# Spreading the routed-row scatters of the main loop over several head groups on the GPSIMD queue

A Trainium2 kernel in raw Bass, reviewed for correctness before it was run.

## The reference

~~~python
import numpy as np
import jax
import jax.numpy as jnp
def _softmax(x, axis=-1):
    return jax.nn.softmax(x, axis=axis)
def _gelu(x):
    return jax.nn.gelu(x, approximate=True)
def _silu(x):
    return jax.nn.silu(x)
def _sigmoid(x):
    return jax.nn.sigmoid(x)
def _layernorm(x, axis=-1, eps=1e-05):
    m = jnp.mean(x, axis=axis, keepdims=True)
    v = jnp.var(x, axis=axis, keepdims=True)
    return (x - m) / jnp.sqrt(v + eps)
def _scatter_add(tgt, idx, src, axis=0):
    return tgt.at[idx].add(src)
def _segment_sum(src, seg, n):
    return jax.ops.segment_sum(src, seg, n)
kernel_name = 'mk_macaron_d1_jaxref_r8_9aa959'
def setup_inputs(seed: int=0):
    np.random.seed(seed)
    _w = jnp.asarray
    def _L0_attn_setup():
        import jax, jax.numpy as jnp
        import numpy as np
        D_MODEL = 128
        N_HEAD = 16
        N_KV_HEAD = 4
        HEAD_DIM = D_MODEL // N_HEAD
        N_GROUP = N_HEAD // N_KV_HEAD
        ROPE_BASE = 10000.0
        ROPE_DIM = HEAD_DIM
        def _rope_tables(seq_len, dtype):
            half = ROPE_DIM // 2
            inv_freq = 1.0 / ROPE_BASE ** (jnp.arange(0, half, dtype=jnp.float32) * 2.0 / ROPE_DIM)
            pos = jnp.arange(seq_len, dtype=jnp.float32)
            freqs = pos[:, None] * inv_freq[None, :]
            return (jnp.cos(freqs).astype(dtype), jnp.sin(freqs).astype(dtype))
        def _apply_rope(t):
            S = t.shape[2]
            cos, sin = _rope_tables(S, t.dtype)
            half = ROPE_DIM // 2
            t1 = t[..., :half]
            t2 = t[..., half:ROPE_DIM]
            rot = jnp.concatenate([t1 * cos - t2 * sin, t1 * sin + t2 * cos], axis=-1)
            if ROPE_DIM < t.shape[-1]:
                rot = jnp.concatenate([rot, t[..., ROPE_DIM:]], axis=-1)
            return rot
        key = jax.random.key(seed)
        ks = jax.random.split(key, 5)
        B, S = (1, 512)
        sd = 1.0 / np.sqrt(D_MODEL)
        x = jax.random.normal(ks[0], (B, S, D_MODEL), dtype=jnp.float32)
        w_q = jax.random.normal(ks[1], (D_MODEL, N_HEAD * HEAD_DIM), dtype=jnp.float32) * sd
        w_k = jax.random.normal(ks[2], (D_MODEL, N_KV_HEAD * HEAD_DIM), dtype=jnp.float32) * sd
        w_v = jax.random.normal(ks[3], (D_MODEL, N_KV_HEAD * HEAD_DIM), dtype=jnp.float32) * sd
        w_o = jax.random.normal(ks[4], (D_MODEL, D_MODEL), dtype=jnp.float32) * sd
        return {'x': x, 'w_q': w_q, 'w_k': w_k, 'w_v': w_v, 'w_o': w_o}
    _L0_attn_in = _L0_attn_setup()
    def _L0_ffn_setup():
        import jax, jax.numpy as jnp
        import numpy as np
        B, N, D, H, E = (4, 128, 128, 16, 8)
        DK = D // H
        HID = 4 * D
        EPS = 1e-05
        def _layernorm(x, w, b):
            m = jnp.mean(x, axis=-1, keepdims=True)
            v = jnp.mean(jnp.square(x - m), axis=-1, keepdims=True)
            return (x - m) * jax.lax.rsqrt(v + EPS) * w + b
        def _msa(x, w_qkv, w_proj):
            b, n, d = x.shape
            qkv = (x @ w_qkv).reshape(b, n, 3, H, DK)
            q = qkv[:, :, 0].transpose(0, 2, 1, 3)
            k = qkv[:, :, 1].transpose(0, 2, 1, 3)
            v = qkv[:, :, 2].transpose(0, 2, 1, 3)
            attn = jnp.einsum('bhnd,bhmd->bhnm', q, k) * (1.0 / np.sqrt(DK))
            attn = jax.nn.softmax(attn, axis=-1)
            y = jnp.einsum('bhnm,bhmd->bhnd', attn, v)
            y = y.transpose(0, 2, 1, 3).reshape(b, n, d)
            return y @ w_proj
        def _moe_mlp(x, gate_w, gate_b, w1, w2):
            b, n, d = x.shape
            xf = x.reshape(b * n, d)
            logits = xf @ gate_w + gate_b
            one_hot = jax.nn.one_hot(jnp.argmax(logits, axis=-1), E, dtype=xf.dtype)
            h = jax.nn.gelu(jnp.einsum('td,edh->teh', xf, w1), approximate=True)
            y = jnp.einsum('teh,ehd->ted', h, w2)
            out = jnp.einsum('te,ted->td', one_hot, y)
            return out.reshape(b, n, d)
        key = jax.random.key(seed)
        ks = jax.random.split(key, 8)
        s = 0.02
        return {'x': jax.random.normal(ks[0], (B, N, D), jnp.float32), 'ln1_w': jnp.ones((D,), jnp.float32), 'ln1_b': jnp.zeros((D,), jnp.float32), 'w_qkv': jax.random.normal(ks[1], (D, 3 * D), jnp.float32) * s, 'w_proj': jax.random.normal(ks[2], (D, D), jnp.float32) * s, 'ln2_w': jnp.ones((D,), jnp.float32), 'ln2_b': jnp.zeros((D,), jnp.float32), 'gate_w': jax.random.normal(ks[3], (D, E), jnp.float32) * s, 'gate_b': jnp.zeros((E,), jnp.float32), 'w1': jax.random.normal(ks[4], (E, D, HID), jnp.float32) * s, 'w2': jax.random.normal(ks[5], (E, HID, D), jnp.float32) * s}
    _L0_ffn_in = _L0_ffn_setup()
    _d = {'L0_attn_x': _L0_attn_in['x'], 'L0_attn_w_q': _L0_attn_in['w_q'], 'L0_attn_w_k': _L0_attn_in['w_k'], 'L0_attn_w_v': _L0_attn_in['w_v'], 'L0_attn_w_o': _L0_attn_in['w_o'], 'L0_ffn_ln1_w': _L0_ffn_in['ln1_w'], 'L0_ffn_ln1_b': _L0_ffn_in['ln1_b'], 'L0_ffn_w_qkv': _L0_ffn_in['w_qkv'], 'L0_ffn_w_proj': _L0_ffn_in['w_proj'], 'L0_ffn_ln2_w': _L0_ffn_in['ln2_w'], 'L0_ffn_ln2_b': _L0_ffn_in['ln2_b'], 'L0_ffn_gate_w': _L0_ffn_in['gate_w'], 'L0_ffn_gate_b': _L0_ffn_in['gate_b'], 'L0_ffn_w1': _L0_ffn_in['w1'], 'L0_ffn_w2': _L0_ffn_in['w2']}
    _x0 = _d['L0_attn_x']
    _d['L0_attn_x'] = jax.random.normal(jax.random.fold_in(jax.random.key(seed), 1), (8, 512, 128), dtype=_x0.dtype)
    del _x0
    return _d
def reference(L0_attn_x, L0_attn_w_q, L0_attn_w_k, L0_attn_w_v, L0_attn_w_o, L0_ffn_ln1_w, L0_ffn_ln1_b, L0_ffn_w_qkv, L0_ffn_w_proj, L0_ffn_ln2_w, L0_ffn_ln2_b, L0_ffn_gate_w, L0_ffn_gate_b, L0_ffn_w1, L0_ffn_w2):
    def _L0_attn_ref(x, w_q, w_k, w_v, w_o):
        import jax, jax.numpy as jnp
        import numpy as np
        D_MODEL = 128
        N_HEAD = 16
        N_KV_HEAD = 4
        HEAD_DIM = D_MODEL // N_HEAD
        N_GROUP = N_HEAD // N_KV_HEAD
        ROPE_BASE = 10000.0
        ROPE_DIM = HEAD_DIM
        def _rope_tables(seq_len, dtype):
            half = ROPE_DIM // 2
            inv_freq = 1.0 / ROPE_BASE ** (jnp.arange(0, half, dtype=jnp.float32) * 2.0 / ROPE_DIM)
            pos = jnp.arange(seq_len, dtype=jnp.float32)
            freqs = pos[:, None] * inv_freq[None, :]
            return (jnp.cos(freqs).astype(dtype), jnp.sin(freqs).astype(dtype))
        def _apply_rope(t):
            S = t.shape[2]
            cos, sin = _rope_tables(S, t.dtype)
            half = ROPE_DIM // 2
            t1 = t[..., :half]
            t2 = t[..., half:ROPE_DIM]
            rot = jnp.concatenate([t1 * cos - t2 * sin, t1 * sin + t2 * cos], axis=-1)
            if ROPE_DIM < t.shape[-1]:
                rot = jnp.concatenate([rot, t[..., ROPE_DIM:]], axis=-1)
            return rot
        B, S, _ = x.shape
        q = (x @ w_q).reshape(B, S, N_HEAD, HEAD_DIM).transpose(0, 2, 1, 3)
        k = (x @ w_k).reshape(B, S, N_KV_HEAD, HEAD_DIM).transpose(0, 2, 1, 3)
        v = (x @ w_v).reshape(B, S, N_KV_HEAD, HEAD_DIM).transpose(0, 2, 1, 3)
        q = _apply_rope(q)
        k = _apply_rope(k)
        k = jnp.repeat(k, N_GROUP, axis=1)
        v = jnp.repeat(v, N_GROUP, axis=1)
        scale = 1.0 / jnp.sqrt(jnp.asarray(HEAD_DIM, dtype=x.dtype))
        scores = jnp.einsum('bhqd,bhkd->bhqk', q, k) * scale
        attn = jax.nn.softmax(scores, axis=-1)
        out = jnp.einsum('bhqk,bhkd->bhqd', attn, v)
        out = out.transpose(0, 2, 1, 3).reshape(B, S, D_MODEL)
        return out @ w_o
    def _L0_ffn_ref(x, ln1_w, ln1_b, w_qkv, w_proj, ln2_w, ln2_b, gate_w, gate_b, w1, w2):
        import jax, jax.numpy as jnp
        import numpy as np
        B, N, D, H, E = (4, 128, 128, 16, 8)
        DK = D // H
        HID = 4 * D
        EPS = 1e-05
        def _layernorm(x, w, b):
            m = jnp.mean(x, axis=-1, keepdims=True)
            v = jnp.mean(jnp.square(x - m), axis=-1, keepdims=True)
            return (x - m) * jax.lax.rsqrt(v + EPS) * w + b
        def _msa(x, w_qkv, w_proj):
            b, n, d = x.shape
            qkv = (x @ w_qkv).reshape(b, n, 3, H, DK)
            q = qkv[:, :, 0].transpose(0, 2, 1, 3)
            k = qkv[:, :, 1].transpose(0, 2, 1, 3)
            v = qkv[:, :, 2].transpose(0, 2, 1, 3)
            attn = jnp.einsum('bhnd,bhmd->bhnm', q, k) * (1.0 / np.sqrt(DK))
            attn = jax.nn.softmax(attn, axis=-1)
            y = jnp.einsum('bhnm,bhmd->bhnd', attn, v)
            y = y.transpose(0, 2, 1, 3).reshape(b, n, d)
            return y @ w_proj
        def _moe_mlp(x, gate_w, gate_b, w1, w2):
            b, n, d = x.shape
            xf = x.reshape(b * n, d)
            logits = xf @ gate_w + gate_b
            one_hot = jax.nn.one_hot(jnp.argmax(logits, axis=-1), E, dtype=xf.dtype)
            h = jax.nn.gelu(jnp.einsum('td,edh->teh', xf, w1), approximate=True)
            y = jnp.einsum('teh,ehd->ted', h, w2)
            out = jnp.einsum('te,ted->td', one_hot, y)
            return out.reshape(b, n, d)
        x = x + _msa(_layernorm(x, ln1_w, ln1_b), w_qkv, w_proj)
        x = x + _moe_mlp(_layernorm(x, ln2_w, ln2_b), gate_w, gate_b, w1, w2)
        return x
    x = L0_attn_x
    x = x + 0.5 * _L0_ffn_ref(_layernorm(x, axis=-1), L0_ffn_ln1_w, L0_ffn_ln1_b, L0_ffn_w_qkv, L0_ffn_w_proj, L0_ffn_ln2_w, L0_ffn_ln2_b, L0_ffn_gate_w, L0_ffn_gate_b, L0_ffn_w1, L0_ffn_w2)
    x = x + _L0_attn_ref(_layernorm(x, axis=-1), L0_attn_w_q, L0_attn_w_k, L0_attn_w_v, L0_attn_w_o)
    x = x + 0.5 * _L0_ffn_ref(_layernorm(x, axis=-1), L0_ffn_ln1_w, L0_ffn_ln1_b, L0_ffn_w_qkv, L0_ffn_w_proj, L0_ffn_ln2_w, L0_ffn_ln2_b, L0_ffn_gate_w, L0_ffn_gate_b, L0_ffn_w1, L0_ffn_w2)
    return x
_drawn_inputs = setup_inputs
def setup_inputs(seed=0):
    import zlib
    import numpy as np
    out = dict(_drawn_inputs(seed))
    spreads = {'L0_ffn_ln1_w': (1.0, 0.6),
     'L0_ffn_ln1_b': (0.0, 0.8),
     'L0_ffn_ln2_w': (1.0, 0.6),
     'L0_ffn_ln2_b': (0.0, 2.0),
     'L0_ffn_gate_b': (0.0, 0.295)}
    factors = {'L0_ffn_w_qkv': 8.0, 'L0_ffn_w_proj': 8.0}
    for name, (base, spread) in spreads.items():
        noise = np.random.default_rng([zlib.crc32(name.encode()), seed]).standard_normal(out[name].shape)
        drawn = base * np.exp(spread * noise) if base else spread * noise
        out[name] = jnp.asarray(drawn.astype(out[name].dtype))
    for name, factor in factors.items():
        out[name] = (out[name] * factor).astype(out[name].dtype)
    return out
~~~

## The kernel before

This version passed the check below.

Parts that the change does not touch are left out, as marked.

~~~python
from collections import namedtuple
from contextlib import ExitStack
import numpy as np
import concourse.bass as bass
from concourse import mybir
F32 = mybir.dt.float32
F32R = mybir.dt.float32r
U32 = mybir.dt.uint32
ALU = mybir.AluOpType
ACT = mybir.ActivationFunctionType
AX = mybir.AxisListType
P = 128
B, S, D = 8, 512, 128
H, HD = 16, 8
QT = S // P
NT = B * QT
G, J = 4, 4
NG = B * G
KV = 4
E, HID = 8, 512
HT = HID // P
V1 = HD + 1
HALVES = 2
HT_ROWS = NT // HALVES
NBLK = HT_ROWS + E - 1
EPS = 1e-5
SCALE = float(1.0 / np.sqrt(HD))
MROW = 32
PAIRS = J // 2
KSLOT = PAIRS * S
TILE = 64
ROWS = 4 * HD
VCOLS = G * QT * J * V1
VSLOTS = 3
RING = 4
EXPS = 3
HALF = S // 2
AHEAD = 2
SLOTS = 5
EARLY = 2
RINGX = 8
WEIGHTS = 5
LOOK = 4
FIRST = ((-8, 0), (-8, 2), (-7, 0), (-7, 2), (-6, 0), (-6, 2))
SECOND = ((-4, 0), (-4, 2), (-3, 0), (-3, 2), (-2, 0), (-2, 2))
TAIL = ((1, ((0, 0), (0, 2))), (1, ((1, 0),)), (1, ((1, 2),)), (1, ((2, 0),)), (2, ((2, 2),)), (1, ((3, 0),)), (1, ((5, 0),)),
        (2, ((5, 2),)), (0, ((7, 0),)))
EARLY_AT = 4
W = D + 4
REGION = HT_ROWS * P + P
RANKS = QT * E + E
# ... lines 52 to 66 left out
def batches(eng, body):
    for b in range(B):
        body(b)
def cols(tile, start, n):
    return tile[:, bass.ds(start, n)]
class Core:
    pass
def sems(ctx, nc, tag, names):
    handles, fields, values = [], [], []
    for entry in names.split():
        name, _, n = entry.partition(":")
        new = [nc.alloc_semaphore(name=f"{tag}_{name}{i}") for i in range(int(n or 1))]
# ... lines 79 to 85 left out
    return namedtuple("Sems", fields)(*values)
def inverse_root(eng, link, c, value, out, done=None):
    half, odd = c.root[:, 0:QT], c.root[:, QT:2 * QT]
    link(eng.tensor_scalar(half, value, EPS, None, ALU.add))
    link(eng.tensor_tensor(out, half, c.minus_half[:, :], ALU.pow))
    link(eng.tensor_tensor(odd, out, out, ALU.mult))
# ... lines 92 to 109 left out
def setup(nc, c, a):
    with ExitStack() as ctx:
# ... lines 112 to 126 left out
        @block.gpsimd
        def _(pool):
            nc.gpsimd.memset(c.ident[:, :], 0.0)
            nc.gpsimd.memset(c.upper[:, :], 1.0)
# ... lines 131 to 134 left out
            nc.gpsimd.memset(c.empty[:, :, :], 0.0)
            nc.gpsimd.memset(c.rows[:, :, D:W], 0.0).then_inc(s.spread, 1)
            pool.wait_ge(s.spread, 1)
            nc.gpsimd.iota(c.rows[:, :, D].bitcast(U32), pattern=[[P, NT]], base=0, channel_multiplier=1)
            nc.gpsimd.iota(c.empty[:, :, D].bitcast(U32), pattern=[[P, 2 * E]], base=NT * P, channel_multiplier=1)
            nc.gpsimd.affine_select(out=c.ident[:, :], in_=c.ident[:, :], compare_op=ALU.not_equal, fill=1.0,
# ... lines 141 to 168 left out
def later_loads(c, a):
# ... lines 170 to 172 left out
    loads += [
        (c.sorted_x[(E + (E + 1) * half) * REGION:(E + (E + 1) * half) * REGION + E * P, :].rearrange("(u p) w -> p u w", p=P),
         c.empty[:, E:2 * E, :]) for half in range(HALVES)]
    loads += [
# ... lines 177 to 181 left out
def load_outputs(eng, c, b):
    eng.dma_start(c.rows[:, QT * b:QT * (b + 1), 0:D],
                  c.by_token[b * S:(b + 1) * S, :].rearrange("(t p) d -> p t d", p=P)).then_inc(c.x_loaded[b], 16)
Turn = namedtuple("Turn", "first end engine done")
CONSUMER = {"max": "dve", "rows": "dve", "out": "dve", "gate": "dve", "z": "act", "q": "act", "qs": "act", "k": "act",
            "ks": "act", "v": "act", "a": "act", "proj": "act", "n": "act", "rank": "act"}
BETWEEN = (((-4, 0),), ((-4, 2), (-3, 0), (-3, 2)), ((-2, 0),), ((-2, 2),))
class Plan:
    def __init__(self, kinds, ahead):
# ... lines 191 to 209 left out
        for n in range(self.last, self.last + 8):
            self.both(n)
    def ffn(self, b):
        return self.kinds[b]
    def has(self, b):
        return 0 <= b < len(self.kinds)
    def attended(self, n):
        f = len(self.kinds) - 1
        if n == self.last + 1:
            return f
        return (n - 7) // G if n % G == 3 and 0 <= (n - 7) // G < f else None
    def renormed(self, n):
        f = len(self.kinds) - 2
        if n == self.last + 2:
            return f
        g = (n - 9) // G
        return g if n % G == 1 and self.has(g) and g != f and self.ffn(g) else None
    def ranked(self, n):
        f = len(self.kinds) - 2
        if n == self.last + 3:
            return f
        return f + 1 if n == self.last + 7 else None
    def normed_again(self, n):
        f = len(self.kinds) - 1
        if n == self.last + 2:
            return f
        g = (n - 8) // G
        return g if n % G == 0 and 0 <= g < f and self.ffn(g) else None
    def put(self, names):
        for i, name in enumerate(names):
# ... lines 240 to 248 left out
    def slot(self, n, kt):
        names = []
        r = n % G
        if kt == 0 and self.ranked(n) is not None:
            names += [("rank", self.ranked(n))]
        if self.attended(n) is not None:
            names += [("a" if kt == 0 else "proj", self.attended(n))]
        if self.renormed(n) is not None:
            names += [("n" if kt == 0 else "gate", self.renormed(n))]
        if r == 0 and self.has((n + 8) // G):
            names += [("z" if kt == 0 else "q", (n + 8) // G)]
        if r == 1 and self.has((n + 7) // G) and not self.ffn((n + 7) // G):
            names += [("qs" if kt == 0 else "k", (n + 7) // G)]
        if r == 2 and self.has((n + 6) // G):
            b = (n + 6) // G
            names += [("v" if kt else "k" if self.ffn(b) else "ks", b)]
        return names
    def group(self, n, kt):
        names = []
        if kt == 0 and 1 <= n + 1 < self.last:
            names += [("rows", n + 1)]
        if kt == 2 and 1 <= n <= self.last:
            names += [("out", n - 1)]
# ... lines 272 to 278 left out
def stream(nc, c, ctx, a, label, kinds, past, blocks):
    plan = Plan(kinds, label > 0)
    turns, last = plan.turns, plan.last
    nb = len(kinds)
    first_ffn = kinds.index(True)
    gathers = label > 0
    if True:
        s = sems(ctx, nc, f"s{label}", "filled freed evacuated first max_hi split recip max_rows:5 q_loaded:5 k_loaded:5 "
                 "scores probs pv out_copied links dve_links first_stored:2 var_ready std_ready normed renormed stats:2 moments:2 added combined roped hi lo:2 "
                 "stored:2 choices onehot chosen located scattered:2 tabled table tails:2")
        ring, scp = c.bank[0:RING], c.bank[RING:RING + EXPS]
        outp = c.bank[7]
# ... lines 291 to 303 left out
        def outputs(f):
            return c.rows[:, f % B * QT:(f % B + 1) * QT, 0:D]
        def tokens(tile, b):
            return cols(tile, b % B * S, S)
        def parts(j):
            r = TILE * (j % 2)
# ... lines 310 to 330 left out
        def straight(eng, i, part):
            dst, done = ((c.Q, s.q_loaded[0]), (c.K, s.k_loaded[0]))[i]
            for tile in range(2):
                for copy in range(2):
                    r = TILE * tile + HD * (2 * part + copy if i == 0 else 2 * copy + part)
                    eng.dma_start(dst[r:r + HD, 0:KSLOT].bitcast(F32).rearrange("d (a n) -> d a n", a=PAIRS),
                                  (hi, lo)[part](0)[i][2 * HD * tile:2 * HD * (tile + 1), :]).then_inc(done, 16)
                    yield
        def combine_batch(eng, link, done, b):
            n, y, x = outputs(b), by_token(tokens(c.Y, b)), by_token(tokens(c.X, b))
            link(eng.tensor_tensor(n, n, y, ALU.add))
            link(eng.tensor_scalar(n, n, 0.5, None, ALU.mult))
            done(eng.tensor_tensor(x, x, n, ALU.add))
        def norm_batch(eng, link, b, root):
# ... lines 345 to 348 left out
            link(eng.tensor_tensor(n, x, each(mean), ALU.subtract))
            if plan.ffn(b):
                link(eng.tensor_tensor(y, n, each(r), ALU.mult))
                link(eng.tensor_tensor(both, r, r, ALU.mult))
# ... lines 353 to 363 left out
        def sum_experts(eng, link, out, x, temp):
# ... lines 365 to 367 left out
            link(eng.tensor_tensor(out, two[:, :, 0], two[:, :, 1], ALU.add))
        def half_of(f):
            return (f - first_ffn) // (B // HALVES)
        def tile_of(f):
            return QT * ((f - first_ffn) % (B // HALVES))
        def ends_half(f):
            return tile_of(f) + QT == HT_ROWS
        def ranks_at(i):
            return cols(c.rank, i % 2 * RANKS, RANKS)
        def count(eng, link, f):
            i = f - first_ffn
            eng.wait_ge(s.onehot, i + 1)
            wait(eng, s.chosen, i)
            onehot = cols(c.onehot, i % 2 * QT * E, QT * E)
            for t in range(QT):
                ins = eng.tensor_tensor(prior(c, half_of(f), tile_of(f) + t + 1), prior(c, half_of(f), tile_of(f) + t), onehot[:, t * E:(t + 1) * E], ALU.add)
                if t < QT - 1:
                    link(ins)
            ins.then_inc(s.chosen, 1)
            eng.wait_ge(s.chosen, i + 1)
        def locate(eng, link, f, temp):
            i = f - first_ffn
            released(eng, *(("gate", f + 1) if f < nb - 2 else ("rank", f)))
            place, total = temp[:, 40:40 + QT * E], temp[:, 72:72 + QT]
            onehot = cols(c.onehot, i % 2 * QT * E, QT * E)
            link(eng.tensor_tensor(te(place), te(ranks_at(i)[:, 0:QT * E]), outer(cols(c.first, half_of(f) * E, E), QT), ALU.add))
            link(eng.tensor_tensor(place, place, onehot, ALU.mult))
            sum_experts(eng, link, total, place, temp)
            eng.tensor_copy(c.pos[:, QT * i:QT * (i + 1)], total).then_inc(s.located, 1)
        def rotate_batch(eng, link, i, b):
            x = full(b)[i]
# ... lines 399 to 401 left out
        def whole_ready(eng, i, b):
            if plan.ffn(b):
                released(eng, "k" if i else "q", b)
            else:
                eng.wait_ge(s.hi, 2 * b + i + 1)
        def write_tails(eng, half, experts):
            eng.wait_ge(s.tabled, half + 1)
            for expert in experts:
                at = half * E + expert
                row = eng.value_load(c.tail_at[0:1, at:at + 1], min_val=0, max_val=HALVES * (E + 1) * REGION - P)
                eng.dma_start(c.sorted_x[bass.ds(row, P), :], c.empty[:, expert, :]).then_inc(s.tails[half], 16)
                yield
        def sync(sp):
            def clear_rows(g):
                sp.wait_ge(c.zeroed, 16)
                for tile in range(2):
                    r = TILE * tile + ROWS
                    sp.dma_start(c.Q[r:r + 2 * HD, g * KSLOT:(g + 1) * KSLOT].bitcast(F32), c.zero_rows).then_inc(s.q_loaded[g], 16)
            def load(n):
# ... lines 421 to 425 left out
                if n >= SLOTS or label:
                    clear_rows(g)
                for tile in range(2):
                    sp.dma_start(c.Q[TILE * tile:TILE * tile + ROWS, g * KSLOT:(g + 1) * KSLOT].bitcast(F32),
                                 c.q_scratch[n % NG, tile, :, :]).then_inc(s.q_loaded[g], 16)
                if n == 1 or n % G == 0:
                    stored(sp, 1, n // G + 1)
                for tile in range(2):
                    for copy in range(2):
                        r = TILE * tile + 2 * HD * copy
                        sp.dma_start(c.K[r:r + 2 * HD, g * KSLOT:(g + 1) * KSLOT].bitcast(F32),
                                     c.k_scratch[n % NG, tile, :, :]).then_inc(s.k_loaded[g], 16)
            def rows_of_max(n):
                g = n % SLOTS
                if n:
                    released(sp, "rows", n)
                else:
                    sp.wait_ge(s.first, 2)
                for tile in range(2):
                    r = TILE * tile + ROWS
                    sp.dma_start(c.Q[r:r + 2, g * KSLOT:(g + 1) * KSLOT].bitcast(F32).rearrange("i (a n) -> i a n", n=P),
                                 c.maxT[16 * tile:16 * tile + 16, n % 2 * P:(n % 2 + 1) * P].bitcast(F32))\
                        .then_inc(s.max_rows[g], 16)
            def opening():
# ... lines 450 to 480 left out
                        late_loads(sp, c, a)
                    if n == 0 and label == 1:
                        blocks.all_stored(sp, HALVES * NBLK)
                        for b in range(B // HALVES, B):
                            load_outputs(sp, c, b)
                    if n >= 1 and later:
                        dst, src = later.pop(0)
                        sp.dma_start(dst, src).then_inc(c.rest, 16)
                for g in range(SLOTS):
                    sp.wait_ge(s.max_rows[g], 32 * len(range(g, last, SLOTS)))
                if label == 0:
                    sp.wait_ge(c.rest, 16 * len(later_loads(c, a)))
            def routed(half):
                sp.wait_ge(s.tails[half], 16 * E)
                sp.wait_ge(s.scattered[half], 16 * HT_ROWS)
                sp.wait_ge(s.table, half + 1)
            def tail():
                for _ in write_tails(sp, 0, range(E)):
                    pass
                routed(0)
                yield from pause(NBLK)
                yield from write_tails(sp, 1, range(0, E, 2))
                routed(1)
            return opening, main, tail
        def gpsimd(pool):
            link = chain(pool, s.links)
            r = c.rstd[:, 0:QT]
            def combine_outputs(b):
                pool.wait_ge(c.x_loaded[b], 32)
                combine_batch(nc.gpsimd, link, lambda ins: ins.then_inc(s.combined, 1), b)
            def norm(b):
                pool.wait_ge(s.moments[0], b + 1)
                pool.wait_ge(s.normed, b)
                filled(pool, "z", b - 1)
                norm_batch(nc.gpsimd, link, b, lambda value, out: inverse_root(nc.gpsimd, link, c, value, out))
                pool.wait_ge(s.normed, b + 1)
            def norm_again(f):
                i = f - first_ffn
                pool.wait_ge(s.moments[1], i + 1)
                mean, var = c.moments[:, 1, :, 0], c.moments[:, 1, :, 1]
                y, n = by_token(tokens(c.Y, f)), outputs(f)
                inverse_root(pool, link, c, var, r)
                link(nc.gpsimd.tensor_tensor(n, y, each(mean), ALU.subtract))
                nc.gpsimd.tensor_tensor(n, n, each(r), ALU.mult).then_inc(s.renormed, 1)
                pool.wait_ge(s.renormed, i + 1)
            def scatter(f):
                i = f - first_ffn
                pool.wait_ge(s.located, i + 1)
                for t in range(QT * i, QT * (i + 1)):
                    nc.gpsimd.indirect_dma_start(
                        c.sorted_x[:, :], bass.IndirectOffsetOnAxis(ap=c.pos[:, t:t + 1], axis=0),
                        c.rows[:, t, :], None).then_inc(s.scattered[half_of(f)], 16)
            def scatter_slowly(f):
                i = f - first_ffn
                pool.wait_ge(s.located, i + 1)
                for t in range(QT * i, QT * (i + 1)):
                    nc.gpsimd.indirect_dma_start(
                        c.sorted_x[:, :], bass.IndirectOffsetOnAxis(ap=c.pos[:, t:t + 1], axis=0),
                        c.rows[:, t, :], None).then_inc(s.scattered[half_of(f)], 16)
                    yield
            def rotate(i, b):
                released(pool, "ks" if i else "qs", b)
                rotate_batch(nc.gpsimd, link, i, b)
            def low_part(i, b):
                whole_ready(pool, i, b)
                if not apart(b):
                    stored(pool, i, b)
                nc.gpsimd.tensor_tensor(lo(b)[i].bitcast(F32R), full(b)[i], hi(b)[i], ALU.subtract).then_inc(s.lo[i], 1)
                pool.wait_ge(s.lo[i], b + 1)
                for _ in store(pool, i, b, s.stored[i], (0, 1)):
                    pass
            def add(f):
                released(pool, "proj", f)
                res = tokens(c.Y if plan.ffn(f) else c.X, f)
                nc.gpsimd.tensor_tensor(res, res, c.added[:, :], ALU.add).then_inc(s.added, 1)
                pool.wait_ge(s.added, f + 1)
            def root_early(b):
                pool.wait_ge(s.moments[0], b + 1)
                wait(pool, s.normed, b)
                inverse_root(pool, link, c, c.moments[:, 0, :, 1], r, lambda ins: ins.then_inc(s.std_ready, 1))
                pool.wait_ge(s.std_ready, b + 1)
            def opening():
                if label == 0:
                    nc.gpsimd.memset(c.K[:, :].bitcast(F32), -1.0).then_inc(c.k_clear, 1)
                    nc.gpsimd.memset(c.V[:, :], 1.0).then_inc(c.v_clear, 1)
                else:
                    yield from pause(EARLY_AT + 2)
                    root_early(0)
                    yield from pause(4)
                    root_early(1)
                    yield
                    combine_outputs(EARLY)
                    yield from pause(5)
                    rotate(0, 1)
                    yield
                    low_part(0, 1)
                    rotate(1, 1)
                    yield from pause(2)
                    low_part(1, 1)
            def main():
                for n in range(-4, last):
                    k = n % G
                    if plan.normed_again(n) is not None:
                        norm_again(plan.normed_again(n))
                    if n == -3:
                        norm(EARLY)
                    if label and n < 0:
                        continue
                    if k == 1:
                        b = (n + 7) // G
                        if b and plan.has(b) and plan.ffn(b):
                            low_part(0, b)
                        elif b and plan.has(b):
                            rotate(0, b)
                        if gathers and EARLY < (n + 11) // G < B:
                            combine_outputs((n + 11) // G)
                        f = (n - 13) // G
                        if 0 <= f < nb - 3 and plan.ffn(f):
                            locate(nc.gpsimd, link, f, c.temp[0])
                            scatter(f)
                    if k == 2:
                        b = (n + 6) // G
                        if b and plan.has(b) and plan.ffn(b):
                            low_part(1, b)
                        elif b and plan.has(b):
                            low_part(0, b)
                            rotate(1, b)
                    if k == 3:
                        b = (n + 5) // G
                        if b and plan.has(b) and not plan.ffn(b):
                            low_part(1, b)
                        if (n + 9) // G > EARLY and plan.has((n + 9) // G):
                            norm((n + 9) // G)
                        f = (n - 11) // G
                        if 0 <= f < nb - 2 and plan.ffn(f):
                            count(nc.gpsimd, link, f)
                    if plan.attended(n) is not None:
                        add(plan.attended(n))
            def tail():
                for length, slots in TAIL:
                    for d, kt in slots:
                        if (d, kt) == (0, 2):
                            norm_again(nb - 2)
                        if (d, kt) == (1, 2):
                            add(nb - 1)
                        if (d, kt) == (2, 0):
                            norm_again(nb - 1)
                    if slots[0][0] < 2:
                        yield from pause(length)
                yield
                for f in range(nb - 3, nb):
                    yield from scatter_slowly(f)
            return opening, main, tail
        def tensor(pe):
            def bank_for(*name):
                t = turns[name]
                for u in range(t.first, t.end):
                    if u >= RING:
                        engine, done = plan.release[u - RING]
                        pe.wait_ge(s.freed if engine == "dve" else s.evacuated, done)
                return ring[t.first % RING]
            def fill(ins, *name):
                t = turns[name]
                ins.then_inc(s.filled, t.end - t.first)
            def max_score(n, qt, j):
                bank = bank_for("max", n, qt, j)
                fill(nc.tensor.matmul(bank, q4[parts(j), n % SLOTS, j // 2, qt * P:(qt + 1) * P],
                                      k4[parts(j), n % SLOTS, j // 2, :], start=True, stop=True), "max", n, qt, j)
            def turn_max(n):
                pe.wait_ge(s.split, n + 1)
                bank = bank_for("rows", n) if n else outp
                ins = nc.tensor.transpose(bank[0:32, 0:P], c.split[:, 32 * (n % 2):32 * (n % 2) + 32].bitcast(F32), c.ident[:, :])
                if n:
                    fill(ins, "rows", n)
                else:
                    ins.then_inc(s.first, 1)
            def score(n, kt, j):
                x = (n * QT + kt) * J + (j ^ 1)
                wait(pe, s.probs, x - EXPS + 1)
                nc.tensor.matmul(scp[x % EXPS][:, :], k4[parts(j), n % SLOTS, j // 2, kt * P:(kt + 1) * P],
                                 q4[parts(j), n % SLOTS, j // 2, :], start=True, stop=True).then_inc(s.scores, 1)
            def weigh(n, kt, half):
                if half == 0:
                    pe.wait_ge(s.probs, (n * QT + kt + 1) * J)
# ... lines 665 to 686 left out
            def project(kind, b):
                if kind in ("q", "k"):
                    w = c.wqk if plan.ffn(b) else c.wqk_mid
                else:
                    w = c.wqk_rot
# ... lines 692 to 695 left out
            def project_v(b):
                wv, nv = (c.wv_ffn, D) if plan.ffn(b) else (c.wv, KV * HD)
                bank = bank_for("v", b)
                released(pe, "z", b)
# ... lines 700 to 710 left out
            def project_out(f):
                bank = bank_for("proj", f)
                released(pe, "a", f)
                if label == 0 and f == 0:
                    pe.wait_ge(c.late, 16 * c.late_loads)
                weight = c.wproj if plan.ffn(f) else c.wo
                for t in range(QT):
                    ins = nc.tensor.matmul(bank[:, t * P:(t + 1) * P], c.turned[:, t * P:(t + 1) * P], weight[:, :],
                                           start=True, stop=True)
                fill(ins, "proj", f)
            def turn_renormed(f):
                bank = bank_for("n", f)
                pe.wait_ge(s.renormed, f - first_ffn + 1)
                n = outputs(f)
                for t in range(QT):
                    ins = nc.tensor.transpose(bank[:, t * P:(t + 1) * P], n[:, t, :], c.ident[:, :])
                fill(ins, "n", f)
            def gate(f):
                bank = bank_for("gate", f)
                released(pe, "n", f)
                for t in range(QT):
                    ins = nc.tensor.matmul(bank[:, t * E:(t + 1) * E], c.turned[:, t * P:(t + 1) * P], c.gate_w[:, :],
                                           start=True, stop=True)
                if first_ffn < f < nb - 1:
                    ins = ranks(bank[:, QT * E:QT * E + RANKS], f - 1)
                fill(ins, "gate", f)
            def ranks(out, f):
                i = f - first_ffn
                pe.wait_ge(s.chosen, i + 1)
                n = QT * E
                nc.tensor.matmul(out[:, 0:n], c.upper[:, :], cols(c.onehot, i % 2 * n, n), start=True, stop=False)
                ins = nc.tensor.matmul(out[:, 0:n], c.ones[:, :], cols(c.before, ((HT_ROWS + 1) * half_of(f) + tile_of(f)) * E, n),
                                       start=False, stop=True)
                if ends_half(f):
                    ins = nc.tensor.matmul(out[:, n:n + E], c.ones[:, :], prior(c, half_of(f), HT_ROWS), start=True, stop=True)
                return ins
            def rank(f):
                fill(ranks(bank_for("rank", f), f), "rank", f)
            def group(n, kt):
                for kind, i in plan.groups.get((n, kt), ()):
                    if kind == "rows":
                        turn_max(i)
                    elif kind == "rank":
# ... lines 754 to 829 left out
        def scalar(act):
# ... lines 831 to 838 left out
            def copy_z(b, bank):
                if b:
                    filled(act, "v", b - 1)
                if plan.ffn(b):
                    ins = nc.scalar.activation(c.zT[:, :], bank, ACT.Identity, bias=c.ln[:, 1:2], scale=c.ln[:, 0:1])
                else:
                    ins = nc.scalar.activation(c.zT[:, :], bank, ACT.Copy)
                evacuated(ins, "z", b)
            def copy_qk(kind, b, bank):
# ... lines 848 to 854 left out
                ins = nc.scalar.activation(full(b)[i], bank, ACT.Copy)
                if plan.ffn(b):
                    ins = nc.scalar.activation(hi(b)[i].bitcast(F32R), bank, ACT.Copy)
                evacuated(ins, kind, b)
# ... lines 859 to 861 left out
            def copy_v(b, bank):
                if label == 0 and b == 0:
                    act.wait_ge(c.v_clear, 1)
                v = cols(c.V, b % VSLOTS * VCOLS, VCOLS)
                if plan.ffn(b):
                    ins = nc.scalar.activation(v.rearrange("p (h e) -> p h e", e=V1)[:, :, 0:HD],
                                               bank.rearrange("p (h d) -> p h d", d=HD), ACT.Copy)
# ... lines 869 to 874 left out
            def copy_attended(f, bank):
                if f == nb - 1:
                    filled(act, "gate", f - 2)
                elif f:
                    filled(act, "gate" if plan.ffn(f - 1) else "proj", f - 1)
                evacuated(nc.scalar.activation(c.turned[:, :], bank, ACT.Copy), "a", f)
            def copy_added(f, bank):
                wait(act, s.added, f)
                evacuated(nc.scalar.activation(c.added[:, :], bank, ACT.Copy), "proj", f)
            def copy_rank(f, bank):
                i = f - first_ffn
                wait(act, s.located, i - 1)
                n = RANKS if ends_half(f) else QT * E
                evacuated(nc.scalar.activation(ranks_at(i)[:, 0:n], bank[:, 0:n], ACT.Copy), "rank", f)
            def copy_renormed(f, bank):
                if f == nb - 2:
                    filled(act, "proj", nb - 1)
                elif f == nb - 1:
                    filled(act, "gate", nb - 2)
                evacuated(nc.scalar.activation(c.turned[:, :], bank, ACT.Identity, bias=c.ln[:, 3:4],
                                               scale=c.ln[:, 2:3]), "n", f)
            def group(n, kt):
                if kt == 0 and n % G == 2 and plan.has((n + 6) // G) and not plan.ffn((n + 6) // G):
                    high_part(0, (n + 6) // G)
                if kt == 0 and n % G == 3 and plan.has((n + 5) // G) and not plan.ffn((n + 5) // G):
                    high_part(1, (n + 5) // G)
                for kind, i in plan.groups.get((n, kt), ()):
# ... lines 902 to 919 left out
            def roots(b):
                for i in range(1 + plan.ffn(b)):
                    act.wait_ge(s.var_ready, sum(1 + plan.ffn(x) for x in range(b)) + i + 1)
                    nc.scalar.activation(c.root[:, QT:2 * QT], c.root[:, 0:QT], ACT.Sqrt).then_inc(s.std_ready, 1)
            def send_first():
# ... lines 925 to 981 left out
        def vector(dve):
# ... lines 983 to 1002 left out
            def copy_rows(n):
                if n >= 2:
                    dve.wait_ge(s.max_rows[(n - 2) % SLOTS], 32 * ((n - 2) // SLOTS + 1))
                if n:
                    bank = ring[turns["rows", n].first % RING]
                    filled(dve, "rows", n)
                else:
                    bank = outp
                    dve.wait_ge(s.first, 1)
                ins = nc.vector.tensor_copy(cols(c.maxT, n % 2 * P, P), bank[0:32, 0:P])
                if n:
                    freed(ins, "rows", n)
                else:
                    ins.then_inc(s.first, 1)
# ... lines 1017 to 1026 left out
            def add_gate_bias(f):
                if label == 0 and f == 0:
                    dve.wait_ge(c.late, 16 * c.late_loads)
                filled(dve, "gate", f)
                i = f - first_ffn
                bank = ring[turns["gate", f].first % RING]
                ins = nc.vector.tensor_tensor(
# ... lines 1034 to 1036 left out
                    ALU.add)
                if 0 < i and f < nb - 1:
                    wait(dve, s.located, i - 2)
                    n = RANKS if ends_half(f - 1) else QT * E
                    ins = nc.vector.tensor_copy(ranks_at(i - 1)[:, 0:n], bank[:, QT * E:QT * E + n])
                freed(ins, "gate", f)
            def group(n, kt):
                for kind, i in plan.groups.get((n, kt), ()):
                    if kind == "rows":
                        copy_rows(i)
                    elif kind == "out":
                        normalise(i)
                    elif kind == "gate":
                        add_gate_bias(i)
                        if i >= nb - 2:
                            for step in range(5):
                                choose(i, step)
                            count(nc.vector, link, i)
                        if i == nb - 2:
                            locate(nc.vector, link, nb - 3, c.temp[1])
                    elif kind == "rank" and i >= nb - 2:
                        locate(nc.vector, link, i, c.temp[1])
                        if i == nb - 1:
                            table(1)
            def statistics(which, src, tiles):
# ... lines 1062 to 1084 left out
            def before_norm_again(f, kt):
                y, i = tokens(c.Y, f), f - first_ffn
                if kt == 0:
                    dve.wait_ge(s.added, f + 1)
# ... lines 1089 to 1093 left out
            def choose(f, step):
                i = f - first_ffn
                wait(dve, s.choices, 4 * i + step)
                lg, onehot = cols(c.logits, i % 2 * QT * E, QT * E), cols(c.onehot, i % 2 * QT * E, QT * E)
# ... lines 1098 to 1108 left out
                else:
                    wait(dve, s.located, i - 1)
                    nc.vector.tensor_tensor(te(onehot), te(mask), inner(best, E), ALU.is_equal).then_inc(s.onehot, 1)
            def choices(n, kt):
# ... lines 1113 to 1156 left out
            def root_first(value, out):
                roots[0] += 1
                if label:
                    dve.wait_ge(s.std_ready, roots[0])
                    return
                nc.vector.tensor_scalar(c.root[:, 0:QT], value, EPS, None, ALU.add).then_inc(s.var_ready, 1)
                dve.wait_ge(s.std_ready, roots[0])
                link(nc.vector.reciprocal(out, c.root[:, QT:2 * QT]))
# ... lines 1165 to 1234 left out
def experts(nc, c, ctx):
# ... lines 1236 to 1265 left out
    def sync(sp):
        def block(i):
            wait(sp, s.stored[i % ring], 16 * (i // ring))
            row = sp.value_load(at_block(c.row_at, i), min_val=0, max_val=HALVES * (E + 1) * REGION - P)
            sp.dma_start(x_sb(i), c.sorted_x[bass.ds(row, P), :]).then_inc(s.loaded[i % ring], 16)
        return block
    def gpsimd(pool):
        def block(i):
            pool.wait_ge(s.out_copied, i + 1)
            nc.gpsimd.indirect_dma_start(
                c.by_token[:, :], bass.IndirectOffsetOnAxis(ap=x_sb(i)[:, D:D + 1].bitcast(U32), axis=0),
                y_sb[i % ring], None).then_inc(s.stored[i % ring], 16)
        return block
    def tensor(pe):
# ... lines 1280 to 1389 left out
def build(nc, a, out):
    with ExitStack() as ctx:
        def sb(name, shape, dt=F32):
            return ctx.enter_context(nc.sbuf_tensor(name, shape, dt))
        c = Core()
        c.nc = nc
        c.late, c.weights = ctx.enter_context(nc.semaphore("late")), ctx.enter_context(nc.semaphore("weights"))
        c.x_loaded = [ctx.enter_context(nc.semaphore(f"x_loaded{b}")) for b in range(B)]
        c.late_loads = 3
        c.q_clear, c.k_clear, c.v_clear = (ctx.enter_context(nc.semaphore(n)) for n in ("q_clear", "k_clear", "v_clear"))
        c.rest, c.zeroed = ctx.enter_context(nc.semaphore("rest")), ctx.enter_context(nc.semaphore("zeroed"))
# ... lines 1401 to 1430 left out
        c.banks = banks = ctx.enter_context(nc.psum_tensor("banks", [P, 8 * 512], F32))
        c.bank = [banks[:, i * 512:(i + 1) * 512] for i in range(8)]
        c.q_scratch = nc.dram_tensor("q_scratch", [NG, 2, ROWS, KSLOT], F32).ap()
        c.k_scratch = nc.dram_tensor("k_scratch", [NG, 2, 2 * HD, KSLOT], F32).ap()
        c.zero_rows = nc.dram_tensor("zero_rows", [2 * HD, KSLOT], F32).ap()
        c.sorted_x = nc.dram_tensor("sorted_x", [HALVES * (E + 1) * REGION, W], F32).ap()
        c.by_token = nc.dram_tensor("by_token", [NT * P + 2 * E * P, D], F32).ap()
        setup(nc, c, a)
        with ExitStack() as parts:
# ... lines 1440 to 1456 left out
            with whole as engines:
# ... lines 1458 to 1460 left out
                @engines.gpsimd
                def _(pool):
                    program("gpsimd", pool)
                @engines.tensor
# ... lines 1465 to 1472 left out
def rope_tables():
# ... lines 1474 to 1477 left out
    return (np.tile(np.concatenate([cos, cos]), (H, 1)), np.tile(np.concatenate([-sin, sin]), (H, 1)))
def by_tile(heads):
    return np.asarray(heads).reshape(G, PAIRS, 2, HD, -1).transpose(0, 2, 3, 1, 4).reshape(P, -1)
def kernel(**inputs):
# ... lines 1482 to 1505 left out
    for k, v in data.items():
        arrays[f"in_{k}"] = v
        args[k] = nc.dram_tensor(f"in_{k}", v.shape, mybir.dt.from_np(v.dtype), kind="ExternalInput").ap()
    out = nc.dram_tensor("out_x", (B, S, D), F32, kind="ExternalOutput").ap()
# ... lines 1510 to 1513 left out
~~~

## The change

The token rows of a feed-forward batch go to their expert regions of `sorted_x` by four indirect DMAs, one per 128-token tile. Instead of issuing all four straight after `locate`, the main loop now issues them at separate points: tile 0 at the end of group k=1, tile 1 at the end of k=2, and tiles 2 and 3 at the start and end of k=3. This keeps a burst of descriptor generation from standing in front of the low-part stores and normalisations on the same engine. `scatter` now handles one tile, and the tail's `scatter_slowly` calls it tile by tile.

~~~diff
--- before.py
+++ after.py
@@ -522,22 +522,18 @@
                 inverse_root(pool, link, c, var, r)
                 link(nc.gpsimd.tensor_tensor(n, y, each(mean), ALU.subtract))
                 nc.gpsimd.tensor_tensor(n, n, each(r), ALU.mult).then_inc(s.renormed, 1)
                 pool.wait_ge(s.renormed, i + 1)
-            def scatter(f):
+            def scatter(f, tile):
                 i = f - first_ffn
+                t = QT * i + tile
                 pool.wait_ge(s.located, i + 1)
-                for t in range(QT * i, QT * (i + 1)):
-                    nc.gpsimd.indirect_dma_start(
-                        c.sorted_x[:, :], bass.IndirectOffsetOnAxis(ap=c.pos[:, t:t + 1], axis=0),
-                        c.rows[:, t, :], None).then_inc(s.scattered[half_of(f)], 16)
+                nc.gpsimd.indirect_dma_start(
+                    c.sorted_x[:, :], bass.IndirectOffsetOnAxis(ap=c.pos[:, t:t + 1], axis=0),
+                    c.rows[:, t, :], None).then_inc(s.scattered[half_of(f)], 16)
             def scatter_slowly(f):
-                i = f - first_ffn
-                pool.wait_ge(s.located, i + 1)
-                for t in range(QT * i, QT * (i + 1)):
-                    nc.gpsimd.indirect_dma_start(
-                        c.sorted_x[:, :], bass.IndirectOffsetOnAxis(ap=c.pos[:, t:t + 1], axis=0),
-                        c.rows[:, t, :], None).then_inc(s.scattered[half_of(f)], 16)
+                for tile in range(QT):
+                    scatter(f, tile)
                     yield
             def rotate(i, b):
                 released(pool, "ks" if i else "qs", b)
                 rotate_batch(nc.gpsimd, link, i, b)
@@ -596,17 +592,19 @@
                             combine_outputs((n + 11) // G)
                         f = (n - 13) // G
                         if 0 <= f < nb - 3 and plan.ffn(f):
                             locate(nc.gpsimd, link, f, c.temp[0])
-                            scatter(f)
                     if k == 2:
                         b = (n + 6) // G
                         if b and plan.has(b) and plan.ffn(b):
                             low_part(1, b)
                         elif b and plan.has(b):
                             low_part(0, b)
                             rotate(1, b)
                     if k == 3:
+                        f = (n - 13) // G
+                        if 0 <= f < nb - 3 and plan.ffn(f):
+                            scatter(f, 2)
                         b = (n + 5) // G
                         if b and plan.has(b) and not plan.ffn(b):
                             low_part(1, b)
                         if (n + 9) // G > EARLY and plan.has((n + 9) // G):
@@ -615,8 +613,11 @@
                         if 0 <= f < nb - 2 and plan.ffn(f):
                             count(nc.gpsimd, link, f)
                     if plan.attended(n) is not None:
                         add(plan.attended(n))
+                    f = (n - 13) // G
+                    if k and 0 <= f < nb - 3 and plan.ffn(f):
+                        scatter(f, (0, 0, 1, 3)[k])
             def tail():
                 for length, slots in TAIL:
                     for d, kt in slots:
                         if (d, kt) == (0, 2):
~~~

## The check

The check is the build for the chip, then a run in the instruction-level simulator with its race detector on. The run must end, and the outputs must be finite and agree with the reference within bounds. The ways it can end:

A. it passes
B. a data race: two accesses to the same memory (SBUF, PSUM or DRAM) that nothing orders, a PSUM bank conflict among them
C. a semaphore race: a wait that different increments can meet, or an increment or clear that is not ordered with a wait and can change what the wait sees
D. deadlock or hang: instructions wait on each other for ever, whether the build finds the cycle, the simulator stops, or the run times out
E. NaN or inf turns up in an output or on the way
F. wrong values: finite, but they differ from the reference by more than the check allows
G. a read of memory that was never written or still holds another tile's data, or an access out of bounds
H. the build refuses the kernel: no space, an operand or instruction that the hardware rules do not allow, or a check of the builder such as low-precision accumulation
I. the chip stops the program with an error

## The review, before the run

**Trip arithmetic.** This is the first risk, because a lost or doubled tile would leave `routed` waiting or write rows wrongly.
- With n = 4g+k, `(n - 13) // G` gives g-3 for k = 1, 2 and 3: the numerators are 4g-12, 4g-11 and 4g-10. At k = 0 it would give g-4, but `if k and ...` excludes that.
- All three groups of one g therefore name the same f.
- The tuple `(0, 0, 1, 3)[k]` gives tiles 0, 1 and 3, and the line at the head of `if k == 3` gives tile 2. Each tile is issued once.
- In the k = 3 block `f` is reassigned by `f = (n - 11) // G` for `count`. It is recomputed before the final scatter, so no stale value is used.

**Loop end.** The largest f in `main` is nb-4. Its k = 1 group is n = 4nb-3 and its k = 3 group is n = 4nb-1. The line setting `plan.last` is not shown. `attended`, `normed_again` and the tail (`norm_again(nb - 2)` at d = 0) all fit last = 4nb, so n = last-1 is still inside `range(-4, last)`. For the second stream, the groups skipped by `if label and n < 0` have negative f.

**`s.scattered`.** `sp.wait_ge(s.scattered[half], 16 * HT_ROWS)` needs 16 DMAs per half.
- `main` covers i = 0..4 and the tail covers i = 5..7, assuming eight feed-forward batches per stream.
- Half 0 gets 4×4 = 16. Half 1 gets 4 from `main` and 12 from the tail, also 16.
- Only the full total is waited for in the code shown, so the order of completion inside a half does not matter.

**`c.pos`.** `locate` writes columns `QT * i:QT * (i + 1)` and increments `s.located`. Every `scatter` still has `pool.wait_ge(s.located, i + 1)`. For i ≤ 4 the increment comes from the same queue at k = 1, so the later waits are already met. DVE increments `located` only for i = 5..7. The first of those hangs on gate nb-2, which needs the pool's tail `norm_again(nb - 2)`, so it cannot stand in for a pool increment. Columns are distinct per i, so the next `locate` touches other bytes.

**`c.rows` read later than before.** This place deserves the least trust.
- The scatter of f = g-3 now overlaps more pool work: `norm((n + 9) // G)` for batch g+3, and `norm_again` for g-1 in the next group.
- Rows are indexed by `f % B` with B = 8, and g-3 differs from g+3 by 6 and from g-1 by 2.
- The first batch to share its slot is f+8, which lies past nb for every feed-forward f in either stream (nb = 8 with first_ffn = 0; nb = 16 with first_ffn = 8).
- Reuse by `load_outputs` in the next stream comes on SP after `routed(0)` and `routed(1)`.
- The rows' own producer, `norm_again(f)`, runs at n = 4f+8 and ends with `pool.wait_ge(s.renormed, i + 1)`, well before 4f+13.

**`sorted_x`.** Destination rows are unchanged. `write_tails` was already concurrent with scatters, and its blocks start after each expert's rows. The constant empty blocks go to region E of each half.

**Deadlock.** Nothing waits on `scattered` except SP's tail. The new waits are already satisfied in `main`. In the tail only repeats of the first wait are added, and `s.located` only rises while the stream runs, so a `>=` wait on it that has been met stays met.

**Structure.** `scatter_slowly` still yields four times per f, so tail interleaving is unchanged. `main` remains a plain function. Operand shapes, dtypes and the offset AP `c.pos[:, t:t + 1]` are the same expressions. No arithmetic changes, so numerics are as before.

**Remaining doubt.** The hidden lines of `norm_batch`, `normalise` and the stream-merging code could use `c.rows` in a way not visible here.

Chances: A 94%, B 2%, C 1%, D 1%, E 0.3%, F 1%, G 0.3%, H 0.3%, I 0.1%.

Forecast: A

## The result

The version passed the check. It also gave the right result on a Trainium2 chip.

## An earlier try

An earlier version of this change deadlocked:

~~~text
DeadlockException: Deadlock detected!
simulate(): machine quiescent with 5 timeline(s) still parked — deadlock:
  core 0 I-10543: parked on SemWait { wait: SyncWait { sync_type: semaphore, id: 122, ant_name: Some("e_loaded7"), wait_mode: sem_ge_imm, wait_value: Some(48), wait_reg: None }, receive_overhead_ns: 12 }
  core 0 I-1104: parked on SemWait { wait: SyncWait { sync_type: semaphore, id: 189, ant_name: Some("s0_scattered1"), wait_mode: sem_ge_imm, wait_value: Some(256), wait_reg: None }, receive_overhead_ns: 0 }
  core 0 I-23481: parked on SemWait { wait: SyncWait { sync_type: semaphore, id: 123, ant_name: Some("e_turned0"), wait_mode: sem_ge_imm, wait_value: Some(24), wait_reg: None }, receive_overhead_ns: 4 }
  core 0 I-32956: parked on SemWait { wait: SyncWait { sync_type: semaphore, id: 126, ant_name: Some("e_hidden0"), wait_mode: sem_ge_imm, wait_value: Some(23), wait_reg: None }, receive_overhead_ns: 11 }
  core 0 I-4054: parked on SemWait { wait: SyncWait { sync_type: semaphore, id: 129, ant_name: Some("e_out_copied0"), wait_mode: sem_ge_imm, wait_value: Some(22), wait_reg: None }, receive_overhead_ns: 8 }
[cut]
~~~

From that version to this one:

~~~diff
--- before.py
+++ after.py
@@ -595,31 +595,34 @@
                             locate(nc.gpsimd, link, f, c.temp[0])
                     if k == 2:
                         b = (n + 6) // G
                         if b and plan.has(b) and plan.ffn(b):
                             low_part(1, b)
                         elif b and plan.has(b):
                             low_part(0, b)
                             rotate(1, b)
                     if k == 3:
+                        f = (n - 13) // G
+                        if 0 <= f < nb - 3 and plan.ffn(f):
+                            scatter(f, 2)
                         b = (n + 5) // G
                         if b and plan.has(b) and not plan.ffn(b):
                             low_part(1, b)
                         if (n + 9) // G > EARLY and plan.has((n + 9) // G):
                             norm((n + 9) // G)
                         f = (n - 11) // G
                         if 0 <= f < nb - 2 and plan.ffn(f):
                             count(nc.gpsimd, link, f)
                     if plan.attended(n) is not None:
                         add(plan.attended(n))
                     f = (n - 13) // G
-                    if 0 <= f < nb - 3 and plan.ffn(f):
-                        scatter(f, (n - 13) % G)
+                    if k and 0 <= f < nb - 3 and plan.ffn(f):
+                        scatter(f, (0, 0, 1, 3)[k])
             def tail():
                 for length, slots in TAIL:
                     for d, kt in slots:
                         if (d, kt) == (0, 2):
                             norm_again(nb - 2)
                         if (d, kt) == (1, 2):
                             add(nb - 1)
                         if (d, kt) == (2, 0):
                             norm_again(nb - 1)
~~~

## Which parts matter

Each of these was run through the same check:

- the change without its part at lines 609 to 609 (from `b = (n + 5) // G`) of the kernel before: deadlocked ("DeadlockException: Deadlock detected! / simulate(): machine quiescent with 11 timeline(s) still parked — deadlock: /   core 0 I-23188: parked on SemWait { wait: SyncWait { sync_type: semaphore, id: 123, ant_name: Some("e_turned0"), wait_mode: sem_ge_imm, wait_value: Some(1), wait_reg: None }, receive_overhead_ns: 8 }")

## Why

The change splits one burst of four indirect DMAs per batch into four separate points, so the first thing to keep right is that each tile is issued exactly once. SP makes a missing one fatal. In its `tail`, `routed(half)` runs `sp.wait_ge(s.scattered[half], 16 * HT_ROWS)`, which is 256, or sixteen DMAs of 16. Fifteen leave SP parked.

**The count in this version.** Write n = 4g+k. For k = 1, 2 and 3, `(n - 13) // G` is g-3. The tuple `(0, 0, 1, 3)[k]` gives tiles 0, 1 and 3 in those groups, and `scatter(f, 2)` gives tile 2 in the k = 3 group. All four tiles of f are issued by n = 4f+15. In stream 0, taking eight batches (the list of kinds is in lines left out), `f < nb - 3` makes `main` cover f = 0 to 4. Half 0 gets 4×4 = 16 DMAs, and half 1 gets 4 from f = 4 plus 12 from `scatter_slowly`, again 16.

**The earlier try.** It used `scatter(f, (n - 13) % G)` with no test of k. There tile 3 of f fell at n = 4f+16, the k = 0 group of the next round. For f = nb-4 that is n = 4nb. The loop is `range(-4, last)`, and if last is 4nb that trip does not exist. Tile 3 of f = 4 is then never issued, `scattered[1]` stops at 240, and SP stays at 256.

The report agrees: it shows `s0_scattered1` with `wait_value: Some(256)`. In code order the waiter is SP in `tail`, at `routed(1)`, after `routed(0)` and half of the second half's tail writes. The holder would be a Pool instruction in `main` that was never emitted. This is a missing increment, not a cycle. The `e_` waits in the report fit an expert pipeline held up behind blocks that SP did not go on to feed.

**The k = 3 part.** Without the added lines at `b = (n + 5) // G`, tile 2 of f = 0 to 4 is missing. `scattered[0]` would stop at 12×16 = 192, so SP would stop at `routed(0)`. That run deadlocked, and the line printed has `e_turned0` waiting for 1. This fits an expert stage that had not got through its first block.

**The index `f`.** In the k = 3 block `f = (n - 11) // G` is set for `count` and equals g-2. The line `f = (n - 13) // G` before the last scatter restores g-3. Without it, the Pool queue would wait for `s.located` of batch g-2 before reaching that batch's own `locate` in the next k = 1 group, and would hold itself there (not run).

**Offsets.** Every `scatter` has `pool.wait_ge(s.located, i + 1)`. In `main` the increment comes from `locate` at k = 1, earlier in the same queue, and each `locate` writes its own columns of `c.pos`.

**Source rows.** The DMAs now read `c.rows[:, t, :]` up to two groups later. Slots go by `f % B` with B = 8. A later writer on Pool, `norm_again` for g-1, differs from g-3 by 2, so it uses another slot. The next stream's `load_outputs` in SP's `main` comes after the earlier stream's `routed`, if the streams run in turn (the lines that place them are left out). The race detector found nothing.

**Not settled.** The line that sets `plan.last` is left out; that it is 4nb is inferred from the pass and the earlier deadlock together. No timing is shown, so whether spreading the scatters helps is open.

## On a chip

This version also gave the right result on a Trainium2 chip, so the simulator's pass was borne out there, though one result does not cover every DMA timing. By the DMA page of the Trainium skill ("DMA: Bandwidth & Descriptors"), when DMAs in flight share a semaphore an intermediate total does not tell which has landed. The printed code waits on `s.scattered` only for the full 256, so it does not depend on that order.

## The review in hindsight

The forecast was right. The step that decided it was the count by residue: "at k = 0 it would give g-4, but `if k and ...` excludes that", followed by the loop-end check that the last k = 3 group, n = 4nb-1, "is still inside `range(-4, last)`". That is the boundary on which the earlier try failed, one group further on at n = 4nb. The sum of 4 from `main` and 12 from the tail for half 1 named the total that the earlier try missed by one DMA.

The review also saw that `f` is reassigned for `count` and recomputed before the last scatter. It inferred last = 4nb from other functions, since the line was not shown, and said so; the runs agree with it. It put its least trust in `c.rows`, where the runs found no trouble. The place where a slip did break the kernel was the loop end, which it had checked and closed.

## What to carry to other kernels

When a burst of DMAs is spread over later loop trips, write down the trip of the last piece for the last batch and compare it with the loop's end. A piece that slides one trip past the end is not issued by the loop. Then add up the increments for each semaphore against the full total that is waited for: here, by the count above, one missing DMA of sixteen left 240 against 256 and stopped the program. If the loop body reuses an index variable, check its value at each point where a piece is issued.
